# A change to a kernel

A Trainium2 kernel in raw Bass. Each change is traced through the code before it is run; then its result is given, and at the end why.

## The inputs

The reference program's inputs, by name, type and shape:

~~~text
L0_attn_x: float32 [1, 2048, 128]
L0_attn_Wq: float32 [16, 128, 64]
L0_attn_Wk: float32 [16, 128, 64]
L0_attn_Wv: float32 [16, 128, 64]
L0_attn_Wp: float32 [1024, 128]
L0_attn_bp: float32 [128]
L0_attn_rel_table: float32 [33, 16]
L0_ffn_w_gate: float32 [352, 128]
L0_ffn_w_up: float32 [352, 128]
L0_ffn_w_down: float32 [128, 352]
~~~

## The kernel

This version passes the check below. Parts that the changes do not touch are left out, as marked.

~~~python
from contextlib import ExitStack
import concourse.bass as bass
from concourse import mybir
F32 = mybir.dt.float32
F16 = mybir.dt.float16
BF16 = mybir.dt.bfloat16
I32 = mybir.dt.int32
ALU = mybir.AluOpType
ACT = mybir.ActivationFunctionType
AX = mybir.AxisListType
RMAX = bass.bass_isa.ReduceOp.max
P = 128
T = 2048
C = 128
H = 16
D = 64
I = 352
BLOCK = 16
MAX_REL = 16
NT = T // P
NC4 = T // 512
NCH = T // 256
BAND = P + MAX_REL
VW = 2 * D + 2
BIG = 2.0 ** 100
MASK = -(2.0 ** 64)
LINE = 2 * P + MAX_REL
EPS = 1e-5
GROUPS = []
# ... lines 30 to 33 left out
NG = len(GROUPS)
LAST_GROUP = [max(g for g in range(NG) if GROUPS[g][0] == c) for c in range(NCH)]
def group_columns(g):
    _, tiles = GROUPS[g]
    return tiles[-1][1] + tiles[-1][2]
def band_regions(g):
    c, tiles = GROUPS[g]
    out = []
    for j, col, _ in tiles:
        if j == 2 * c:
            out.append((col, BAND, 0))
        if j == 2 * c + 1:
            out.append((col, P, 0))
        if j == 2 * c - 1:
            out.append((col, MAX_REL, P))
    return out
BANDED = [g for g in range(NG) if band_regions(g)]
def banded_through(g):
    return sum(1 for x in BANDED if x <= g)
def max_items(tiles):
    items = [([(i, 512 * n, 512, 0)], [4 * i + n]) for i in tiles for n in range((i + 1) // 4)]
    items += [([(i, 512 * ((i + 1) // 4), 384, 0)], [4 * i + (i + 1) // 4]) for i in tiles if i % 4 == 2]
    for keys in (256, 128):
        pair = [i for i in tiles if (i + 1) % 4 == keys // P]
        items.append(([(i, 512 * ((i + 1) // 4), keys, keys * n) for n, i in enumerate(pair)],
                      [4 * i + (i + 1) // 4 for i in pair]))
    return items
NM0 = len(max_items(range(NT // 2)))
MAX_ITEMS = max_items(range(NT // 2)) + max_items(range(NT // 2, NT))
NM = len(MAX_ITEMS)
assert NM % 2 == 0
HI_LAG, LO_LAG, LAG = 1, 2, 4
NR = 4
MAX_AT = 2
SPLIT_SLOT = 12
PEEL = 7
BANK_USES = {1: ("proj", 1, 3), 4: ("mb", 0, 2), 6: ("mb", 0, 3), 10: ("mb", 1, 0), 11: ("mb", 1, 1),
             14: ("proj", 2, 0), 18: ("proj", 2, 1), 19: ("proj", 2, 2)}
ODD_USES = {7: ("tr", 0, 0), 13: ("tr", 0, 1), 16: ("tr", 0, 2)}
EVEN_USES = {5: ("tr", -1, 3), 7: ("v", 2, 0), 9: ("v", 2, 1), 13: ("v", 2, 2), 16: ("v", 2, 3)}
FIRST_HEAD = {**BANK_USES, **EVEN_USES, 4: (None, 0, 0), 0: ("proj", 1, 0), 1: ("proj", 1, 1), 2: ("proj", 1, 2),
              3: ("proj", 1, 3), 5: ("mb", 0, 2), 6: ("mb", 0, 3)}
ITEM_COUNTS = [2, 1, 2, 1, 1, 2, 2, 2, 2, 3, 2, 2, 1, 2, 2, 2, 1, 2, 2, 2]
ITEMS_AT = [list(range(sum(ITEM_COUNTS[:k]), sum(ITEM_COUNTS[:k + 1]))) for k in range(NG)]
assert sum(ITEM_COUNTS) == NM
FIRST_COUNTS = [6, 5, 5, 5, 5] + [2] * 5 + [2, 2, 3, 2, 2, 2, 2, 3, 2, 2]
assert sum(FIRST_COUNTS[:5]) == NM - NM0 and sum(FIRST_COUNTS[5:]) == sum(ITEM_COUNTS[:NG - MAX_AT])
def slot_items(u, heads):
    h, s = divmod(u, NG)
    if h == 0:
        a = sum(FIRST_COUNTS[:s]) + NM0
        return [divmod(n, NM) for n in range(a, a + FIRST_COUNTS[s])]
    head = h if s < MAX_AT else h + 1
    return [(head, n) for n in ITEMS_AT[(s - MAX_AT) % NG]] if head < heads else []
LAST_FIRST_USE = ("mb", 0, 1)
def bank_use(u, heads=10 ** 9):
    h, s = divmod(u, NG)
    uses = FIRST_HEAD if h == 0 else {**BANK_USES, **(ODD_USES if h % 2 else EVEN_USES)}
    kind, dh, c = uses.get(s, (None, 0, 0))
    hh = h + dh
    if kind is None or hh < 0 or hh >= heads:
        return None
    return kind, hh, c
def use_before(u, heads):
    u -= 1
    while u >= 0 and not bank_use(u, heads):
        u -= 1
    return bank_use(u, heads) if u >= 0 else LAST_FIRST_USE
def layer_kernel(nc, x, wq, wk, wv, wp, bp, rel_table, w_gate, w_up, w_down, out):
    band_dram = nc.dram_tensor("band_scratch", (2, H, LINE), F32, kind="Internal").ap()
    with ExitStack() as ctx:
        def sb(name, shape, dt=F32):
            return ctx.enter_context(nc.sbuf_tensor(name, shape, dt))
        def pb(name, cols):
            return ctx.enter_context(nc.psum_tensor(name, [P, cols], F32))
        def sem(name):
            return ctx.enter_context(nc.semaphore(name))
        st = [pb("scoresT0", 1024), pb("scoresT1", 1024)]
        mx = pb("max_scores", 1024)
        ov = pb("out_acc", 512)
        misc = pb("misc", 512)
        xb = sb("x_tokens", [P, NT, C])
        xt = sb("x_channels", [P, T])
        vo = sb("v_then_out", [P, H, NT * VW // 2])
        v16 = vo[:].rearrange("p h n -> p (h n)").bitcast(F16).rearrange("p (n w) -> p n w", w=VW)
        bias_keys = sb("bias_keys", [P, H, BAND])
        bias_max = sb("bias_max", [P, H, BAND], BF16)
        wqk = [sb(f"wqk{p}", [P, P]) for p in range(2)]
        w_units = sb("w_units", [P, P])
        w_scaled = sb("w_scaled", [P, P])
        w16 = sb("w_parts", [P, 2, 2, P], F16)
        x16 = sb("x_parts", [P, 2, T], F16)
        vs = [sb(f"v_head{p}", [P, NT * VW], F16) for p in range(2)]
        t_hi = sb("qk_hi", [P, T], F16)
        t_lo = sb("qk_lo", [P, T], F16)
        ops = sb("score_operands", [P, 8, T], F16)
        ma = [ops[:, p, :] for p in (0, 1)]
        sa = [ops[:, 2 + p, :] for p in (0, 1)]
        mb = [ops[:, 4 + p, :] for p in (0, 1)]
        sc = [ops[:, 6 + p, :] for p in (0, 1)]
        pr = sb("probs", [P, NR, 1024])
        pp = sb("probs_parts", [P, 8, 1024], F16)
        ph = [pp[:, b, :] for b in range(4)]
        pl = [pp[:, 4 + b, :] for b in range(4)]
        on = sb("out_pair", [P, NT, P])
        mxp = sb("max_parts", [P, NT, 4])
        mxt = sb("max_tiles", [P, NT])
        m16 = sb("max16", [P, NT], F16)
        mx_top = sb("mx_top", [P, 1])
        rden = sb("rden", [P, 2])
        id32 = sb("id32", [P, P])
        id16 = sb("id16", [P, P], F16)
        idb = sb("idb", [P, P], BF16)
        table = sb("table", [P, H])
        pick = sb("pick", [P, 2 * MAX_REL])
        stat = sb("stat", [P, 9])
        big = sb("largest", [P, 9])
        k8 = sb("scales", [P, 22])
        wv16 = sb("wv_parts", [P, 2, H * D], F16)
        wraw, wgu = xt[:, 0:6 * C + I], xt[:, 6 * C + I:6 * C + 3 * I]
        late = 6 * C + 3 * I
# ... lines 155 to 187 left out
        v_bank = [st[0][:, 0:512], st[0][:, 512:1024], st[1][:, 0:512], st[1][:, 512:1024]]
        first_bank = [mx[:, 0:512], mx[:, 512:1024], ov[:, 0:512], misc[:, 0:512]]
        def ot(pair):
            v = vo[:].rearrange("p (q two) n -> p q (two n)", two=2)
            return v[:, bass.ds(pair, 1), 0:T].rearrange("p q n -> p (q n)")
# ... lines 193 to 205 left out
        w_mul, w_high, w_low = sem("w_mul"), sem("w_high"), sem("w_low")
        w_place = sem("w_place")
        w_units_ready, x_high, x_low = sem("w_units_ready"), sem("x_high"), sem("x_low")
        w_loaded = [sem("w_loaded0"), sem("w_loaded1")]
        v_loaded = [sem("v_loaded0"), sem("v_loaded1")]
        proj_ready, qk_hi, qk_lo = sem("proj_ready"), sem("qk_hi_done"), sem("qk_lo_done")
        shuf = [sem(f"shuffled{c}") for c in range(2)]
        mx_filled, mx_reduced, m16_ready = sem("mx_filled"), sem("mx_reduced"), sem("m16_ready")
        mxt_ready = sem("mxt_ready")
        mb_ready, mb_done = sem("mb_ready"), sem("mb_done")
        st_ready, exp_done, hi_done, lo_done = sem("st_ready"), sem("exp_done"), sem("hi_done"), sem("lo_done")
        pv_done, rden_ready, norm_done = sem("pv_done"), sem("rden_ready"), sem("norm_done")
        tr_ready, tr_done = sem("tr_ready"), sem("tr_done")
        out_sem = sem("out_sem")
        y_ps, y_sb, yt_ps, res_rd, var_rd, std_rd = (sem(n) for n in ("y_ps", "y_sb", "yt_ps", "res_rd", "var_rd", "std_rd"))
        hround, hround_pool, z_rd = sem("hround"), sem("hround_pool"), sem("z_rd")
        xq_rd, xqt_ps, xqt_rd, gu_ps, silu_rd, hid_rd, hscale_rd, ha_rd, hr_rd, hq_rd, hqt_ps, hqt_rd, z_ps, fin_rd = (
            sem(n) for n in ("xq_rd", "xqt_ps", "xqt_rd", "gu_ps", "silu_rd", "hid_rd", "hscale_rd", "ha_rd", "hr_rd",
                             "hq_rd", "hqt_ps", "hqt_rd", "z_ps", "fin_rd"))
        def at(i, h, per, k):
            return i * (2 * per) + (h * per + k)
        def held(eng, value):
            if not isinstance(value, int):
                eng.compute_val(value)
            return value
        def load_w(sp, i, h):
            p = h % 2
            for n, w in enumerate((wq, wk)):
                src = w[bass.ds(i * 2 + h, 1), :, :].rearrange("o c d -> (o c) d")
                sp.dma_start(wqk[p][:, D * n:D * n + D], src).then_inc(w_loaded[p], 16)
        def shuffle(sp, i, h, half):
            p = h % 2
            parts = held(sp, at(i, h, NC4, 2 * half + 2))
            free = held(sp, at(i, h - 1, NG, 0)) if h >= 2 else 0
            cols = slice(1024 * half, 1024 * half + 1024)
            sp.wait_ge(qk_lo, parts)
            if h >= 2:
                sp.wait_ge(st_ready, free)
            both = ops[0:D, 2 + p:8:4, cols]
            sp.dma_start(both, t_hi[D:P, cols].rearrange("p (o n) -> p o n", o=1).to_broadcast([D, 2, 1024]))\
                .then_inc(shuf[half], 16)
            for dst, src in ((ma[p][0:D], t_hi[0:D]), (ma[p][D:P], t_hi[0:D]), (sa[p][D:P], t_lo[D:P]),
                             (mb[p][0:D], t_lo[0:D])):
                sp.dma_start(dst[:, cols], src[:, cols]).then_inc(shuf[half], 16)
        def load_v(sp, i, h):
            p = h % 2
            sp.wait_ge(v_lo, NC4 * (i + h // 2 + 1))
            if h >= 2:
                sp.wait_ge(pv_done, at(i, h - 1, NG, 0))
            pair = v16[:, NT * (h - p):NT * (h - p) + 2 * NT, :].rearrange("p (t two) w -> p t two w", two=2)
            sp.dma_start(vs[p][:].rearrange("p (t w) -> p t w", w=VW), pair[:, :, p, :]).then_inc(v_loaded[p], 16)
        def fetch(sp, i, h, more=True):
            shuffle(sp, i, h, 0)
            if more:
                if h == 1:
                    sp.wait_ge(proj_ready, NC4)
                else:
                    sp.wait_ge(w_low, at(i, h - 1, 1, 0))
                load_w(sp, i, h + 1)
            shuffle(sp, i, h, 1)
            load_v(sp, i, h)
        def misc_free(pe, i, event):
            kind, h, c = event
            if kind == "proj":
                pe.wait_ge(qk_lo, at(i, h, NC4, c + 1))
            elif kind == "mb":
                pe.wait_ge(mb_done, at(i, h, NC4, c + 1))
            elif kind == "v":
                pe.wait_ge(v_lo, (i + h // 2) * NC4 + c + 1)
            else:
                pe.wait_ge(tr_done, i * NC4 + ((h - 1) // 2 * NC4 + c + 1))
        def project(pe, i, h, c):
            p = h % 2
            cols = slice(512 * c, 512 * c + 512)
            if h == 0:
                pe.wait_ge(w_loaded[0], 32)
                pe.matmul(first_bank[c], wqk[0][:], xt[:, cols], start=True, stop=True).then_inc(proj_ready, 1)
                return
            pe.wait_ge(w_low, at(i, h, 1, 0))
            for n, (a, b) in enumerate(((0, 0), (0, 1), (1, 0))):
                last = pe.matmul(misc[:, 0:512], w16[:, p, a, :], x16[:, b, cols], start=(n == 0), stop=(n == 2))
            last.then_inc(proj_ready, 1)
        def project_v(pe, i, h, c, bank=None):
            bank = misc[:, 0:512] if bank is None else bank
            q = i + h // 2
            for n in range(4):
                t = slice((4 * c + n) * P, (4 * c + n) * P + P)
                for k, (a, b) in enumerate(((0, 0), (0, 1), (1, 0))):
                    last = pe.matmul(bank[:, P * n:P * n + P], x16[:, a, t], wv16[:, b, P * q:P * q + P],
                                     start=(k == 0), stop=(k == 2))
            last.then_inc(v_ready, 1)
        def max_fill(pe, i, h, n):
            p = h % 2
            segs, _ = MAX_ITEMS[n]
            pe.wait_ge(shuf[0 if n < NM0 else 1], i * 160 + 80 * (h + 1))
            if h or n >= 2:
                pe.wait_ge(mx_reduced, at(i, h, NM, n - 1))
            bank = mx[:, 512 * (n % 2):512 * (n % 2) + 512]
            for t, key, keys, col in segs:
                end = (t + 1) * P
                own = key <= t * P < key + keys
                beside = not own and key <= t * P - MAX_REL < key + keys
                last = pe.matmul(bank[:, col:col + keys], ma[p][:, t * P:t * P + P], sa[p][:, key:key + keys],
                                 start=True, stop=not (own or beside))
                if own:
                    a = max(key, t * P - MAX_REL) if t else 0
                    b0 = a - (t * P - MAX_REL)
                    last = pe.matmul(bank[:, col + a - key:col + end - key], idb[:],
                                     bias_max[:, bass.ds(i * 2 + h, 1), b0:BAND].rearrange("p o n -> p (o n)"),
                                     start=False, stop=True)
                if beside:
                    a = t * P - MAX_REL
                    last = pe.matmul(bank[:, col + a - key:col + keys], idb[:],
                                     bias_max[:, bass.ds(i * 2 + h, 1), 0:MAX_REL].rearrange("p o n -> p (o n)"),
                                     start=False, stop=True)
            last.then_inc(mx_filled, 1)
        def spread_max(pe, i, h, c):
            pe.wait_ge(m16_ready, at(i, h, 2, c // 2 + 1))
            for n in range(4):
                t = 4 * c + n
                last = pe.matmul(misc[:, P * n:P * n + P], m16[:, t:t + 1].to_broadcast([P, P]), id16[:],
                                 start=True, stop=True)
            last.then_inc(mb_ready, 1)
        def scores(pe, i, h, g):
            p, b = h % 2, g % 2
            c, tiles = GROUPS[g]
            if h or g >= 2:
                pe.wait_ge(exp_done, at(i, h, NG, g - 1))
            pe.wait_ge(mb_done, at(i, h, NC4, c // 2 + 1))
            for j, col, w in tiles:
                q0 = 256 * c + 256 - w
                o = st[b][:, col:col + w]
                keys = slice(j * P, j * P + P)
                pe.matmul(o, sa[p][:, keys], ma[p][:, q0:q0 + w], start=True, stop=False)
                last = pe.matmul(o, sc[p][:, keys], mb[p][:, q0:q0 + w], start=False, stop=True)
            last.then_inc(st_ready, 1)
        def weigh(pe, i, h, g):
            p, b = h % 2, g % 4
            c, tiles = GROUPS[g]
            first = g == 0 or GROUPS[g - 1][0] != c
            if first:
                pe.wait_ge(v_loaded[p], i * 16 + (h // 2 + 1) * 16)
                if h or c:
                    pe.wait_ge(norm_done, at(i, h, NCH, c))
            pe.wait_ge(lo_done, at(i, h, NG, g + 1))
            start = first
            for j, col, w in tiles:
                v_hi1 = vs[p][:, j * VW:j * VW + D + 1]
                v_low = vs[p][:, j * VW + D + 1:j * VW + 2 * D + 1]
                for n in range(w // P):
                    a = n + 2 - w // P
                    o = ov[:, a * (D + 1):a * (D + 1) + D + 1]
                    end = j == 2 * c + a
                    pe.matmul(o, ph[b][:, col + P * n:col + P * n + P], v_hi1, start=start, stop=False,
                              skip_group_check=True)
                    start = False
                    pe.matmul(o, pl[b][:, col + P * n:col + P * n + P], v_hi1, start=False, stop=end,
                              skip_group_check=True)
                    last = pe.matmul(o[:, 0:D], ph[b][:, col + P * n:col + P * n + P], v_low, start=False, stop=end,
                                     skip_group_check=True)
            last.then_inc(pv_done, 1)
        def turn_out(pe, i, h, c):
            pe.wait_ge(norm_done, at(i, h, NCH, 2 * c + 2))
            for n in range(4):
                last = pe.transpose(misc[:, P * n:P * n + P], on[:, 4 * c + n, :], id32[:])
            last.then_inc(tr_ready, 1)
        def qk_high(act, i, h, c):
            act.wait_ge(proj_ready, at(i, h, NC4, c + 1))
            if h:
                act.wait_ge(shuf[c // 2], i * 160 + 80 * h)
            act.activation(t_hi[:, 512 * c:512 * c + 512], misc[:, 0:512] if h else first_bank[c], ACT.Copy,
                           scale=s_p if h else s_q).then_inc(qk_hi, 1)
        V_SCALE = 2.0 ** -15 / C
        def v_high(act, i, h, c, bank=None):
            bank = misc[:, 0:512] if bank is None else bank
            q = i + h // 2
            act.wait_ge(v_ready, NC4 * q + c + 1)
            n = 2 * (NT * q + 4 * c)
            act.activation(v16[:, n:n + 8, 0:D], bank.rearrange("p (n d) -> p n d", d=D), ACT.Copy, scale=V_SCALE).then_inc(v_hi, 1)
        def v_low(v, i, h, c, bank=None):
            bank = misc[:, 0:512] if bank is None else bank
            q = i + h // 2
            v.wait_ge(v_hi, NC4 * q + c + 1)
            n = 2 * (NT * q + 4 * c)
            v.scalar_tensor_tensor(v16[:, n:n + 8, D + 1:2 * D + 1], bank.rearrange("p (n d) -> p n d", d=D), V_SCALE,
                                   v16[:, n:n + 8, 0:D], ALU.mult, ALU.subtract).then_inc(v_lo, 1)
        def keep_max(v, i, h, c):
            v.wait_ge(mb_ready, at(i, h, NC4, c + 1))
            if h:
                v.wait_ge(st_ready, at(i, h - 1, NG, 1))
            v.tensor_copy(mb[h % 2][D:P, 512 * c:512 * c + 512], misc[D:P, 0:512]).then_inc(mb_done, 1)
        def keep_out(v, i, h, c):
            v.wait_ge(tr_ready, i * NC4 + ((h - 1) // 2 * NC4 + c + 1))
            v.tensor_copy(ot(i + (h - 1) // 2)[:, 512 * c:512 * c + 512], misc[:, 0:512]).then_inc(tr_done, 1)
        def add_bands(v, i, h, g):
            v.wait_ge(st_ready, at(i, h, NG, g + 1))
            bias = bias_keys[:, bass.ds(i * 2 + h, 1), :]
            own = [col for col, n, b0 in band_regions(g) if b0 == 0]
            beside = [col for col, n, b0 in band_regions(g) if b0 == P]
            for col in beside:
                s = st[g % 2][:, col:col + MAX_REL]
                last = v.tensor_tensor(s, s, bias[:, :, P:BAND].rearrange("p o n -> p (o n)"), ALU.add)
            if own:
                s = st[g % 2][:, own[0]:own[0] + 512].rearrange("p (o n) -> p o n", o=2)[:, :, 0:BAND]
                last = v.tensor_tensor(s, s, bias.to_broadcast([P, 2, BAND]), ALU.add)
            last.then_inc(band_done, 1)
        def exps(act, i, h, g):
            if g in BANDED:
                act.wait_ge(band_done, at(i, h, len(BANDED), banded_through(g)))
            else:
                act.wait_ge(st_ready, at(i, h, NG, g + 1))
            if h or g >= NR:
                act.wait_ge(lo_done, at(i, h, NG, g - NR + 1))
            n = group_columns(g)
            act.activation(pr[:, g % NR, 0:n], st[g % 2][:, 0:n], ACT.Exp, scale=exp_scale).then_inc(exp_done, 1)
        def prob_high(act, i, h, g):
            act.wait_ge(exp_done, at(i, h, NG, g + 1))
            if h or g >= 4:
                act.wait_ge(pv_done, at(i, h, NG, g - 3))
            n = group_columns(g)
            act.activation(ph[g % 4][:, 0:n], pr[:, g % NR, 0:n], ACT.Copy).then_inc(hi_done, 1)
# ... lines 427 to 440 left out
        def prob_low(pool, i, h, g):
            pool.wait_ge(hi_done, at(i, h, NG, g + 1))
            n = group_columns(g)
            pool.tensor_tensor(pl[g % 4][:, 0:n], pr[:, g % NR, 0:n], ph[g % 4][:, 0:n], ALU.subtract).then_inc(lo_done, 1)
        def qk_low(v, i, h, c):
            v.wait_ge(qk_hi, at(i, h, NC4, c + 1))
            cols = slice(512 * c, 512 * c + 512)
            v.scalar_tensor_tensor(t_lo[:, cols], misc[:, 0:512] if h else first_bank[c], s_p if h else s_q, t_hi[:, cols], ALU.mult, ALU.subtract)\
                .then_inc(qk_lo, 1)
        def max_reduce(v, i, h, n):
            segs, outs = MAX_ITEMS[n]
            v.wait_ge(mx_filled, at(i, h, NM, n + 1))
            keys, a = segs[0][2], 512 * (n % 2)
            flat = mxp[:].rearrange("p t n -> p (t n)")
            if len(segs) == 1:
                dst, src = flat[:, outs[0]:outs[0] + 1], mx[:, a:a + keys]
            else:
                dst = flat[:, outs[0]:outs[1] + 1:outs[1] - outs[0]]
                src = mx[:, a:a + 2 * keys].rearrange("p (s k) -> p s k", k=keys)
            v.tensor_reduce(dst, src, AX.X, ALU.max).then_inc(mx_reduced, 1)
        def max_combine(v, i, h, half):
            rows = slice(NT // 2 * half, NT // 2 * half + NT // 2)
            v.wait_ge(mx_reduced, at(i, h, NM, NM if half else NM0))
            v.tensor_reduce(mxt[:, rows], mxp[:, rows, :], AX.X, ALU.max).then_inc(mxt_ready, 1)
            v.wait_ge(mxt_ready, at(i, h, 2, half + 1))
            if h:
                v.wait_ge(mb_ready, at(i, h - 1, NC4, 2 * half + 2))
            v.tensor_scalar(m16[:, rows], mxt[:, rows], 2.0 ** -21, None, ALU.mult, ALU.max, accum_out=mx_top[:]).then_inc(m16_ready, 1)
        def normalise(v, i, h, c):
            v.wait_ge(pv_done, at(i, h, NG, LAST_GROUP[c] + 1))
            o = ov[:, 0:2 * (D + 1)].rearrange("p (a d) -> p a d", a=2)
            if h or c:
                v.wait_ge(norm_done, at(i, h, NCH, c))
            v.reciprocal(rden[:].rearrange("p (a o) -> p a o", o=1), o[:, :, D:D + 1]).then_inc(rden_ready, 1)
            v.wait_ge(rden_ready, at(i, h, NCH, c + 1))
            if h >= 2:
                v.wait_ge(tr_ready, i * NC4 + ((h - 2) // 2 * NC4 + c // 2 + 1))
            v.scalar_tensor_tensor(on[:, 2 * c:2 * c + 2, D * (h % 2):D * (h % 2) + D], o[:, :, 0:D], un_v,
                                   rden[:].rearrange("p (a o) -> p a o", o=1).to_broadcast([P, 2, D]),
                                   ALU.mult, ALU.mult).then_inc(norm_done, 1)
        def lagged(u, lag):
            return divmod(u - lag, NG)
        def slot(engine, eng, i, u, begin=0, end=10 ** 9):
# ... lines 484 to 486 left out
            old = lambda lag: begin <= u - lag < end
            use = bank_use(u, heads)
            items = slot_items(u, heads)
            if engine == "pe":
                if here:
                    scores(eng, i, h, s)
                for head, n in items[:1]:
                    max_fill(eng, i, head, n)
                if use:
                    misc_free(eng, i, use_before(u, heads))
                    {"proj": project, "mb": spread_max, "tr": turn_out, "v": project_v}[use[0]](eng, i, use[1], use[2])
                if old(LAG):
                    weigh(eng, i, *lagged(u, LAG))
                for head, n in items[1:]:
                    max_fill(eng, i, head, n)
            elif engine == "act":
                if here:
                    exps(eng, i, h, s)
                if use and use[0] in ("proj", "v"):
                    {"proj": qk_high, "v": v_high}[use[0]](eng, i, use[1], use[2])
                if old(HI_LAG):
                    prob_high(eng, i, *lagged(u, HI_LAG))
            elif engine == "pool":
                if old(LO_LAG):
                    prob_low(eng, i, *lagged(u, LO_LAG))
                if s == SPLIT_SLOT and h + 2 < heads:
                    split_w(eng, i, h + 2)
            elif engine == "dve":
# ... lines 515 to 518 left out
                if old(LAG) and (u - LAG) % NG in LAST_GROUP:
                    hh, g = lagged(u, LAG)
                    normalise(eng, i, hh, LAST_GROUP.index(g))
                for head, n in items[1:]:
                    max_reduce(eng, i, head, n)
                for head, n in items:
                    if n in (NM0 - 1, NM - 1):
                        max_combine(eng, i, head, n // (NM - 1))
                if use:
                    {"proj": qk_low, "mb": keep_max, "tr": keep_out, "v": v_low}[use[0]](eng, i, use[1], use[2])
        def beside_last_head(engine, eng, u):
            if engine == "dve" and NG + 1 <= u < NG + 21:
                part, step = divmod(u - NG - 1, 10)
                cols = slice(0, 6 * C) if part == 0 else slice(6 * C, 6 * C + I)
                if part == step == 0:
                    eng.wait_ge(t_in, 16 * 7)
                    eng.wait_ge(st_ready, (H - 1) * NG)
                else:
                    eng.wait_ge(wquant, 10 * part + step)
                fp4_step(eng, wraw[:, cols], wraw[:, cols], wa, wb, cols.stop - cols.start, step).then_inc(wquant, 1)
            first = 2 * NG - H // 2 + 1
            if engine == "pe" and first <= u <= 2 * NG:
                if u == first:
                    eng.wait_ge(tr_done, (H // 2 - 1) * NC4 + 1)
                    eng.wait_ge(mx_reduced, H * NM)
                attend(eng, 0, mx[:, 0:512], u - first, u - first + 1)
            if engine == "act" and u == 2 * NG + 1:
                keep_y(eng, 0, mx[:, 0:512])
            if engine == "pe" and 2 * NG + 2 <= u <= 2 * NG + 4:
                turn_weights(eng, u - 2 * NG - 2)
            if engine == "act" and 2 * NG + 2 <= u <= 2 * NG + 4:
                keep_weights(eng, u - 2 * NG - 2)
        def attend(pe, c, bank, first=0, end=H // 2):
            for k in range(first, end):
                last = pe.matmul(bank, wp_sb[:, k, :],
                                 vo[:].rearrange("p (a two) n -> p a (two n)", two=2)[:, k, 512 * c:512 * c + 512],
                                 start=(k == 0), stop=(k == H // 2 - 1))
            if end == H // 2:
                last.then_inc(y_ps, 1)
        def keep_y(act, c, bank):
            act.wait_ge(y_ps, c + 1)
            if c:
                act.wait_ge(yt_ps, c)
            act.activation(yt, bank, ACT.Copy).then_inc(y_sb, 1)
        WEIGHT_BANK = (512, 0, 512)
# ... lines 564 to 578 left out
        def keep_weights(act, n):
            act.wait_ge(wt_ready, n + 1)
            a = WEIGHT_BANK[n]
            if n < 2:
                act.activation(wgu[:, I * n:I * n + I], mx[:, a:a + I], ACT.Copy).then_inc(wt_done, 1)
            else:
                act.activation(wd[:, 0:2, :].rearrange("p k c -> p (k c)"), mx[:, a:a + 2 * C], ACT.Copy)
                act.activation(wd[0:I - 2 * P, 2, :], mx[0:I - 2 * P, a + 2 * C:a + 3 * C], ACT.Copy).then_inc(wt_done, 1)
        def steps(engine, eng):
            for u in range(H * NG + 6):
                slot(engine, eng, 0, u, begin=0, end=H * NG)
                if u >= (H - 2) * NG + PEEL:
                    beside_last_head(engine, eng, u - (H - 2) * NG)
        def fp4_step(v, src, dst, a, b, n, step):
            scales = amax[:, 0:n // BLOCK], qscale[:, 0:n // BLOCK], qinv[:, 0:n // BLOCK]
            if step < 4:
                return fp4_scale_step(v, src, *scales, n, step)
            if step == 4:
                return fp4_divide(v, src, a, scales[2], n)
            if step < 9:
                return fp4_round_step(v, a, b, n, step - 5)
            return fp4_multiply(v, a, dst, scales[1], n)
        def blocks(t, n):
            return t[:, 0:n].rearrange("p (b e) -> p b e", e=BLOCK)
        def wide(t, n):
            return t.rearrange("p (b o) -> p b o", o=1).to_broadcast([P, n // BLOCK, BLOCK])
        def fp4_scales(v, src, most, scale, inverse, n, link):
            for step in range(4):
                link(fp4_scale_step(v, src, most, scale, inverse, n, step))
        def fp4_scale_step(v, src, most, scale, inverse, n, step):
            if step == 0:
                return v.tensor_reduce(most, blocks(src, n), AX.X, ALU.max, apply_absolute_value=True)
            if step == 1:
                return v.tensor_scalar(scale, most, 1.0 / 6.0, 1e-12, ALU.mult, ALU.max)
            if step == 2:
                return v.reciprocal(most, scale)
            return v.tensor_scalar(inverse, most, 1.0 - 2.0 ** -22, None, ALU.mult)
        def fp4_divide(eng, src, a, inverse, n):
            return eng.tensor_tensor(blocks(a, n), blocks(src, n), wide(inverse, n), ALU.mult)
        def fp4_round(v, a, b, n, link):
            for step in range(4):
                link(fp4_round_step(v, a, b, n, step))
        def fp4_round_step(v, a, b, n, step):
            a, b = a[:, 0:n], b[:, 0:n]
            if step == 0:
                return v.tensor_scalar(b.bitcast(I32), a.bitcast(I32), 0x7F800000, None, ALU.bitwise_and)
            if step == 1:
                return v.tensor_scalar(b, b, 1.0, 1.5 * 2.0 ** 22, ALU.max, ALU.mult)
            return v.tensor_tensor(a, a, b, ALU.add if step == 2 else ALU.subtract)
        def fp4_multiply(eng, a, dst, scale, n):
            return eng.tensor_tensor(blocks(dst, n), blocks(a, n), wide(scale, n), ALU.mult)
        NH = 2 * I
        def tile_pair(t, k):
            return t[:, NH * k:NH * k + NH]
        def half_scale(t, k):
            return t[:, NH // BLOCK * k:NH // BLOCK * (k + 1)]
        STAT_SET, PICK_SET, IDS_SET, ROWS_SET, MAX_SET, V_SET = 2, 7, 12, 10, 13, 17
# ... lines 636 to 638 left out
        def _(sp):
# ... lines 640 to 647 left out
            sp.dma_start(wv_sb.rearrange("c (h d) -> c h d", h=H), wv.rearrange("h c d -> c h d")).then_inc(wv_in, 16)
            load_w(sp, 0, 1)
            sp.wait_ge(band_out, 16)
            for s, dst, done in ((1, bands_in.rearrange("p (h c) -> p h c", h=H), band_in), (0, keys_in_sb.rearrange("p (h c) -> p h c", h=H), keys_in)):
                line = bass.AP(tensor=band_dram.tensor, offset=s * H * LINE, ap=[[1, P], [LINE, H], [1, BAND]])
                sp.dma_start(dst, line).then_inc(done, 16)
            shuffle(sp, 0, 0, 0)
            shuffle(sp, 0, 0, 1)
            load_v(sp, 0, 0)
            fetch(sp, 0, 1)
            sp.wait_ge(w_place, 1)
            for n, w in enumerate((w_gate, w_up)):
                for t in range(3):
                    rows = min(P, I - P * t)
                    sp.dma_start(wraw[0:rows, C * (3 * n + t):C * (3 * n + t) + C], w[P * t:P * t + rows, :]).then_inc(t_in, 16)
            sp.dma_start(wraw[:, 6 * C:6 * C + I], w_down).then_inc(t_in, 16)
            for h in range(2, H):
                fetch(sp, 0, h, more=h + 1 < H)
            o = out[0].rearrange("(q t p) c -> q p t c", p=P, t=4)
            for c in range(NC4):
                sp.wait_ge(fin_rd, c + 1)
                sp.dma_start(o[c], res2.rearrange("p (t c) -> p t c", t=4)).then_inc(out_sem, 16)
            sp.wait_ge(out_sem, 16 * NC4)
        @block.gpsimd
        def _(pool):
            pool.memset(id32[:], 0.0).then_inc(consts, 1)
            pool.memset(stat[:], 0.0).then_inc(consts, 1)
            pool.memset(pick[:], 0.0).then_inc(consts, 1)
# ... lines 676 to 690 left out
            pool.tensor_copy(idb[:], id32[:]).then_inc(consts, 1)
            pool.tensor_copy(id16[:], id32[:]).then_inc(consts, 1)
            pool.memset(mxp[:], -BIG).then_inc(consts, 1)
            for p in range(2):
# ... lines 695 to 704 left out
            pool.wait_ge(small_in, 32)
            pool.tensor_tensor(xb[:], xb[:], bp_sb[:].rearrange("p (o c) -> p o c", o=1).to_broadcast([P, NT, C]),
                               ALU.add).then_inc(xbp_ready, 1)
            pool.wait_ge(proj_ready, NC4)
# ... lines 709 to 726 left out
        def _(act):
            act.dma_start(table[0:2 * MAX_REL + 1, :], rel_table).then_inc(table_in, 16)
            for c in range(NC4):
                act.wait_ge(xt_ready, c + 1)
                act.activation(xt[:, 512 * c:512 * c + 512], st[c % 2][:, 0:512], ACT.Copy).then_inc(xt_done, 1)
            act.dma_start(bp_sb[:], bp.rearrange("(o c) -> o c", o=1).to_broadcast([P, C])).then_inc(small_in, 16)
            act.dma_start(wp_sb[:], wp.rearrange("(q p) c -> p q c", p=P)).then_inc(small_in, 16)
            act.wait_ge(scales_ready, 1)
# ... lines 735 to 754 left out
            def root():
                roots[0] += 1
                act.wait_ge(var_rd, roots[0])
                act.activation(rstd[:], ve[:], ACT.Sqrt).then_inc(std_rd, 1)
            def silu(c, t):
                act.wait_ge(gu_ps, 4 * c + t + 1)
                if c:
                    act.wait_ge(ha_rd, 2 * c - 1 + t // 2)
                act.activation(hid[:, I * t:I * t + I], st[t % 2][:, 0:I], ACT.Silu).then_inc(silu_rd, 1)
            def keep_hid(c, k):
                act.wait_ge(hqt_ps, 2 * c + k + 1)
                if c and k == 0:
                    act.wait_ge(z_ps, c)
                for n in range(2):
                    act.activation(hqt[:, 512 * n + 256 * k:512 * n + 256 * k + 256], mx[:, 256 * n:256 * n + 256], ACT.Copy)
                act.activation(hqt[0:rest, 1024 + 256 * k:1024 + 256 * k + 256], mx[0:rest, 512:768], ACT.Copy)\
                    .then_inc(hqt_rd, 1)
            rest = I - 2 * P
            for c in range(NC4 + 2):
                if c < NC4:
# ... lines 775 to 777 left out
                    act.wait_ge(xqt_ps, c + 1)
                    act.activation(xqt, misc[:, 0:512], ACT.Copy).then_inc(xqt_rd, 1)
                if c >= 2:
                    root()
# ... lines 782 to 792 left out
        def _(pe):
            pe.wait_ge(consts, PICK_SET)
            pe.wait_ge(table_in, 16)
            pe.matmul(misc[0:H, 0:2 * MAX_REL], table[0:2 * MAX_REL + 1, :], pick[0:2 * MAX_REL + 1, :],
                      start=True, stop=True).then_inc(band_ps, 1)
            for c in range(NC4):
                pe.wait_ge(x_in[c], 16)
# ... lines 800 to 805 left out
            for c in range(NC4):
                pe.wait_ge(xt_done, c + 1)
                project(pe, 0, 0, c)
            pe.wait_ge(x_low, 1)
            pe.wait_ge(wv_low, 1)
            for c in range(NC4):
                project_v(pe, 0, 0, c, v_bank[c])
            pe.wait_ge(consts, IDS_SET)
            pe.wait_ge(bmax_ready, 1)
            pe.wait_ge(qk_lo, NC4)
            for n in range(NM0):
                max_fill(pe, 0, 0, n)
            for c in range(2):
                if c:
                    misc_free(pe, 0, ("mb", 0, c - 1))
                spread_max(pe, 0, 0, c)
            pe.wait_ge(v_lo, NC4)
            steps("pe", pe)
            pe.wait_ge(exp_done, H * NG)
            pe.wait_ge(tr_done, H // 2 * NC4)
            pe.wait_ge(norm_done, H * NCH)
            def turn_y(c):
                pe.wait_ge(y_sb, c + 1)
                if c:
                    pe.wait_ge(res_rd, c)
                    pe.wait_ge(xqt_rd, c)
                for n in range(4):
                    last = pe.transpose(misc[:, P * n:P * n + P], yt[:, P * n:P * n + P], id32[:])
                last.then_inc(yt_ps, 1)
            def gate_up(c, t):
                b = st[t % 2]
                if t == 0:
                    pe.wait_ge(y_sb, min(c + 2, NC4))
                if 4 * c + t >= 2:
                    pe.wait_ge(hid_rd, 4 * c + t - 1)
                pe.matmul(b[:, 0:I], xqt[:, P * t:P * t + P], wgu[:, 0:I], start=True, stop=True)
                pe.matmul(b[:, 512:512 + I], xqt[:, P * t:P * t + P], wgu[:, I:2 * I], start=True, stop=True)\
                    .then_inc(gu_ps, 1)
            def turn_hid(c, k):
                pe.wait_ge(hq_rd, 2 * c + k + 1)
                if k or c:
                    pe.wait_ge(hqt_rd, 2 * c + k)
                for n in range(3):
                    rows = min(P, I - P * n)
                    for t in range(2):
                        a = I * (2 * k + t) + P * n
                        last = pe.transpose(mx[0:rows, 256 * n + P * t:256 * n + P * t + P], hq[:, a:a + rows], id32[:])
                last.then_inc(hqt_ps, 1)
            turn_y(0)
            pe.wait_ge(wt_done, 3)
            for c in range(NC4 + 1):
# ... lines 857 to 860 left out
                if c < NC4:
                    pe.wait_ge(xq_rd, c + 1)
                    for n in range(4):
                        last = pe.transpose(misc[:, P * n:P * n + P], xq[:, P * n:P * n + P], id32[:])
                    last.then_inc(xqt_ps, 1)
                    pe.wait_ge(xqt_rd, c + 1)
# ... lines 867 to 887 left out
        def _(v):
            n_links = [0]
            def link(ins):
                n_links[0] += 1
                ins.then_inc(dve, 1)
                v.wait_ge(dve, n_links[0])
# ... lines 894 to 898 left out
            v.tensor_reduce(stat[0:2 * MAX_REL + 1, 7:8], table[0:2 * MAX_REL + 1, :], AX.X, ALU.max,
                            apply_absolute_value=True).then_inc(stat_ready, 1)
            for c in range(NC4):
                v.wait_ge(x_in[c], 16)
                v.tensor_reduce(stat[:, c:c + 1], xb[:, 4 * c:4 * c + 4, :].rearrange("p t c -> p (t c)"), AX.X, ALU.max,
                                apply_absolute_value=True).then_inc(stat_ready, 1)
            v.wait_ge(w_in, 32)
            v.tensor_reduce(stat[:, 5:6], wq_all, AX.X, ALU.max, apply_absolute_value=True).then_inc(stat_ready, 1)
            v.tensor_reduce(stat[:, 6:7], wk_all, AX.X, ALU.max, apply_absolute_value=True).then_inc(stat_ready, 1)
            v.wait_ge(wv_in, 16)
            v.tensor_reduce(stat[:, 8:9], wv_sb, AX.X, ALU.max, apply_absolute_value=True).then_inc(stat_ready, 1)
            v.wait_ge(big_ready, 1)
            floor, bound, inv = k8[:, 5:6], k8[:, 6:8], k8[:, 8:10]
            top_x, top_v = tops[:, 0:1], tops[:, 4:5]
            link(v.tensor_reduce(big[:, 4:5], big[:, 0:4], AX.X, ALU.max))
            link(v.tensor_scalar(tops, big[:, 4:9], 1e-30, None, ALU.max))
            link(v.tensor_scalar(floor, tops[:, 3:4], 2.0 / C, 1.0 / C, ALU.mult, ALU.max))
            link(v.scalar_tensor_tensor(bound, tops[:, 1:3], top_x, floor.to_broadcast([P, 2]), ALU.mult, ALU.max))
            link(v.reciprocal(inv, bound))
            link(v.tensor_scalar(s_q[0:D], inv[0:D, 0:1], 2.0 ** 15 / C, None, ALU.mult))
            link(v.tensor_scalar(s_q[D:P], inv[D:P, 1:2], 2.0 ** 15 / C, None, ALU.mult))
            v.sem_inc(scales_ready, 1)
            link(v.reciprocal(units, tops))
            link(v.tensor_scalar(units, units, 2.0 ** 15, None, ALU.mult))
            v.sem_inc(units_ready, 1)
            link(v.scalar_tensor_tensor(f_scale, inv[:, 0:1], D ** 0.5 * (2.0 ** 15 / C) ** 2, inv[:, 1:2],
# ... lines 925 to 929 left out
            for n in range(2):
                link(v.tensor_scalar(w_units[:, D * n:D * n + D], pick[:, 0:1].to_broadcast([P, D]), 0.0, units[:, n + 1:n + 2],
                                     ALU.mult, ALU.add))
                link(v.scalar_tensor_tensor(s_p[D * n:D * n + D], tops[D * n:D * n + D, n + 1:n + 2], 2.0 ** -30,
# ... lines 934 to 937 left out
            for c in range(NC4):
                qk_low(v, 0, 0, c)
            v.wait_ge(x_high, 1)
            v.scalar_tensor_tensor(x16[:, 1, :], xt[:], s_x, x16[:, 0, :], ALU.mult, ALU.subtract).then_inc(x_low, 1)
            v.wait_ge(wv_high, 1)
            v.scalar_tensor_tensor(wv16[:, 1, :], wv_sb, s_w, wv16[:, 0, :], ALU.mult, ALU.subtract).then_inc(wv_low, 1)
            v.wait_ge(consts, V_SET)
            for c in range(NC4):
                v_low(v, 0, 0, c, v_bank[c])
            for n in range(NM0):
                max_reduce(v, 0, 0, n)
            max_combine(v, 0, 0, 0)
            for c in range(2):
                keep_max(v, 0, 0, c)
            v.wait_ge(bkey_ready, 1)
            steps("dve", v)
            v.wait_ge(tr_done, H // 2 * NC4)
            v.wait_ge(pv_done, H * NG)
            norms = [0]
            def norm(src, dst):
                norms[0] += 1
                for t in range(4):
                    last = v.bn_stats(bn[:, t, :], src[:, C * t:C * t + C])
# ... lines 961 to 963 left out
                link(last)
                link(v.tensor_scalar(ve[:], mv[:, :, 1], EPS, None, ALU.add))
                v.reciprocal(ve[:], ve[:]).then_inc(var_rd, 1)
                v.wait_ge(std_rd, norms[0])
# ... lines 968 to 972 left out
            for c in range(NC4 + 2):
                if c > 2:
                    v.wait_ge(fin_rd, c - 2)
                if c < NC4:
                    x1 = xb[:, 4 * c:4 * c + 4, :].rearrange("p t c -> p (t c)")
                    v.wait_ge(yt_ps, c + 1)
                    v.tensor_tensor(res, misc[:, 0:512], x1, ALU.add).then_inc(res_rd, 1)
                    v.wait_ge(res_rd, c + 1)
                    link(norm(res, x1))
# ... lines 982 to 1014 left out
_INS = ['L0_attn_x', 'L0_attn_Wq', 'L0_attn_Wk', 'L0_attn_Wv', 'L0_attn_Wp', 'L0_attn_bp', 'L0_attn_rel_table',
        'L0_ffn_w_gate', 'L0_ffn_w_up', 'L0_ffn_w_down']
_OUTS = [((1, T, C), 'float32')]
def kernel(**inputs):
# ... lines 1019 to 1024 left out
    for name in _INS:
        a = _np.ascontiguousarray(inputs[name])
        arrays[f"in_{name}_dram"] = a
        args.append(nc.dram_tensor(f"in_{name}_dram", a.shape, _mybir.dt.from_np(a.dtype), kind="ExternalInput").ap())
    for i, (shape, dtype) in enumerate(_OUTS):
        dt = _mybir.dt.from_np(_np.dtype(dtype))
        args.append(nc.dram_tensor(f"out_{i}_dram", shape, dt, kind="ExternalOutput").ap())
# ... lines 1032 to 1036 left out
~~~

## The check

Each version is built for the chip and then run in the instruction-level simulator with its race detector on. The run must end, and the outputs must be finite and agree with the reference within bounds. A version can fail by a data race, a semaphore race, a deadlock, NaN or inf, wrong values, a read of memory that it has not written, or a refusal by the build. The simulator fills memory that was never written with NaN and refuses most reads of bytes that still belong to an earlier tile.

## Change 1, to the kernel above

~~~diff
--- before.py
+++ after.py
@@ -64,19 +64,18 @@
 assert NM % 2 == 0
 HI_LAG, LO_LAG, LAG = 1, 2, 4
 NR = 4
-MAX_AT = 2
+MAX_AT = 1
 SPLIT_SLOT = 12
 PEEL = 7
-BANK_USES = {1: ("proj", 1, 3), 4: ("mb", 0, 2), 6: ("mb", 0, 3), 10: ("mb", 1, 0), 11: ("mb", 1, 1),
-             14: ("proj", 2, 0), 18: ("proj", 2, 1), 19: ("proj", 2, 2)}
+BANK_USES = {1: ("proj", 1, 3), 2: ("mt", 0, 1), 10: ("mt", 1, 0), 14: ("proj", 2, 0), 18: ("proj", 2, 1), 19: ("proj", 2, 2)}
 ODD_USES = {7: ("tr", 0, 0), 13: ("tr", 0, 1), 16: ("tr", 0, 2)}
 EVEN_USES = {5: ("tr", -1, 3), 7: ("v", 2, 0), 9: ("v", 2, 1), 13: ("v", 2, 2), 16: ("v", 2, 3)}
-FIRST_HEAD = {**BANK_USES, **EVEN_USES, 4: (None, 0, 0), 0: ("proj", 1, 0), 1: ("proj", 1, 1), 2: ("proj", 1, 2),
-              3: ("proj", 1, 3), 5: ("mb", 0, 2), 6: ("mb", 0, 3)}
+FIRST_HEAD = {**BANK_USES, **EVEN_USES, 0: ("proj", 1, 0), 1: ("proj", 1, 1), 2: ("proj", 1, 2),
+              3: ("proj", 1, 3), 5: ("mt", 0, 1)}
 ITEM_COUNTS = [2, 1, 2, 1, 1, 2, 2, 2, 2, 3, 2, 2, 1, 2, 2, 2, 1, 2, 2, 2]
 ITEMS_AT = [list(range(sum(ITEM_COUNTS[:k]), sum(ITEM_COUNTS[:k + 1]))) for k in range(NG)]
 assert sum(ITEM_COUNTS) == NM
-FIRST_COUNTS = [6, 5, 5, 5, 5] + [2] * 5 + [2, 2, 3, 2, 2, 2, 2, 3, 2, 2]
+FIRST_COUNTS = [6, 5, 5, 5, 5] + [2] * 5 + [2, 3, 3, 2, 2, 2, 3, 3, 2, 2]
 assert sum(FIRST_COUNTS[:5]) == NM - NM0 and sum(FIRST_COUNTS[5:]) == sum(ITEM_COUNTS[:NG - MAX_AT])
 def slot_items(u, heads):
     h, s = divmod(u, NG)
@@ -85,7 +84,7 @@
         return [divmod(n, NM) for n in range(a, a + FIRST_COUNTS[s])]
     head = h if s < MAX_AT else h + 1
     return [(head, n) for n in ITEMS_AT[(s - MAX_AT) % NG]] if head < heads else []
-LAST_FIRST_USE = ("mb", 0, 1)
+LAST_FIRST_USE = ("mt", 0, 0)
 def bank_use(u, heads=10 ** 9):
     h, s = divmod(u, NG)
     uses = FIRST_HEAD if h == 0 else {**BANK_USES, **(ODD_USES if h % 2 else EVEN_USES)}
@@ -100,6 +99,7 @@
         u -= 1
     return bank_use(u, heads) if u >= 0 else LAST_FIRST_USE
 def layer_kernel(nc, x, wq, wk, wv, wp, bp, rel_table, w_gate, w_up, w_down, out):
+    max_dram = nc.dram_tensor("max_scratch", (2, T), F16, kind="Internal").ap()
     band_dram = nc.dram_tensor("band_scratch", (2, H, LINE), F32, kind="Internal").ap()
     with ExitStack() as ctx:
         def sb(name, shape, dt=F32):
@@ -139,6 +139,7 @@
         mxp = sb("max_parts", [P, NT, 4])
         mxt = sb("max_tiles", [P, NT])
         m16 = sb("max16", [P, NT], F16)
+        m_rows = sb("max_rows", [NT // 2, 2, P], F16)
         mx_top = sb("mx_top", [P, 1])
         rden = sb("rden", [P, 2])
         id32 = sb("id32", [P, P])
@@ -212,7 +213,8 @@
         shuf = [sem(f"shuffled{c}") for c in range(2)]
         mx_filled, mx_reduced, m16_ready = sem("mx_filled"), sem("mx_reduced"), sem("m16_ready")
         mxt_ready = sem("mxt_ready")
-        mb_ready, mb_done = sem("mb_ready"), sem("mb_done")
+        mt_ready, mt_done = sem("mt_ready"), sem("mt_done")
+        max_out, mb_done = ([sem(f"{n}{half}") for half in range(2)] for n in ("max_out", "mb_done"))
         st_ready, exp_done, hi_done, lo_done = sem("st_ready"), sem("exp_done"), sem("hi_done"), sem("lo_done")
         pv_done, rden_ready, norm_done = sem("pv_done"), sem("rden_ready"), sem("norm_done")
         tr_ready, tr_done = sem("tr_ready"), sem("tr_done")
@@ -247,6 +249,16 @@
             for dst, src in ((ma[p][0:D], t_hi[0:D]), (ma[p][D:P], t_hi[0:D]), (sa[p][D:P], t_lo[D:P]),
                              (mb[p][0:D], t_lo[0:D])):
                 sp.dma_start(dst[:, cols], src[:, cols]).then_inc(shuf[half], 16)
+        def write_max(sp, i, h, half):
+            sp.wait_ge(mt_done, at(i, h, 2, half + 1))
+            row = max_dram[h % 2, 1024 * half:1024 * half + 1024].rearrange("(t p) -> t p", p=P)
+            sp.dma_start(row, m_rows[:, half, :]).then_inc(max_out[half], 16)
+        def spread_max(sp, i, h, half):
+            sp.wait_ge(max_out[half], 16 * (2 * i + h + 1))
+            if h:
+                sp.wait_ge(st_ready, at(i, h - 1, NG, 1))
+            row = max_dram[h % 2:h % 2 + 1, 1024 * half:1024 * half + 1024]
+            sp.dma_start(mb[h % 2][D:P, 1024 * half:1024 * half + 1024], row.to_broadcast([D, 1024])).then_inc(mb_done[half], 16)
         def load_v(sp, i, h):
             p = h % 2
             sp.wait_ge(v_lo, NC4 * (i + h // 2 + 1))
@@ -256,6 +268,8 @@
             sp.dma_start(vs[p][:].rearrange("p (t w) -> p t w", w=VW), pair[:, :, p, :]).then_inc(v_loaded[p], 16)
         def fetch(sp, i, h, more=True):
             shuffle(sp, i, h, 0)
+            write_max(sp, i, h - 1, 1)
+            spread_max(sp, i, h - 1, 1)
             if more:
                 if h == 1:
                     sp.wait_ge(proj_ready, NC4)
@@ -264,12 +278,14 @@
                 load_w(sp, i, h + 1)
             shuffle(sp, i, h, 1)
             load_v(sp, i, h)
+            write_max(sp, i, h, 0)
+            spread_max(sp, i, h, 0)
         def misc_free(pe, i, event):
             kind, h, c = event
             if kind == "proj":
                 pe.wait_ge(qk_lo, at(i, h, NC4, c + 1))
-            elif kind == "mb":
-                pe.wait_ge(mb_done, at(i, h, NC4, c + 1))
+            elif kind == "mt":
+                pe.wait_ge(mt_done, at(i, h, 2, c + 1))
             elif kind == "v":
                 pe.wait_ge(v_lo, (i + h // 2) * NC4 + c + 1)
             else:
@@ -319,19 +335,16 @@
                                      bias_max[:, bass.ds(i * 2 + h, 1), 0:MAX_REL].rearrange("p o n -> p (o n)"),
                                      start=False, stop=True)
             last.then_inc(mx_filled, 1)
-        def spread_max(pe, i, h, c):
-            pe.wait_ge(m16_ready, at(i, h, 2, c // 2 + 1))
-            for n in range(4):
-                t = 4 * c + n
-                last = pe.matmul(misc[:, P * n:P * n + P], m16[:, t:t + 1].to_broadcast([P, P]), id16[:],
-                                 start=True, stop=True)
-            last.then_inc(mb_ready, 1)
+        def turn_max(pe, i, h, half):
+            pe.wait_ge(m16_ready, at(i, h, 2, half + 1))
+            pe.matmul(misc[0:NT // 2, 0:P], m16[:, NT // 2 * half:NT // 2 * half + NT // 2], id16[:],
+                      start=True, stop=True).then_inc(mt_ready, 1)
         def scores(pe, i, h, g):
             p, b = h % 2, g % 2
             c, tiles = GROUPS[g]
             if h or g >= 2:
                 pe.wait_ge(exp_done, at(i, h, NG, g - 1))
-            pe.wait_ge(mb_done, at(i, h, NC4, c // 2 + 1))
+            pe.wait_ge(mb_done[c // 4], 16 * (2 * i + h + 1))
             for j, col, w in tiles:
                 q0 = 256 * c + 256 - w
                 o = st[b][:, col:col + w]
@@ -389,11 +402,11 @@
             n = 2 * (NT * q + 4 * c)
             v.scalar_tensor_tensor(v16[:, n:n + 8, D + 1:2 * D + 1], bank.rearrange("p (n d) -> p n d", d=D), V_SCALE,
                                    v16[:, n:n + 8, 0:D], ALU.mult, ALU.subtract).then_inc(v_lo, 1)
-        def keep_max(v, i, h, c):
-            v.wait_ge(mb_ready, at(i, h, NC4, c + 1))
+        def keep_max(v, i, h, half):
+            v.wait_ge(mt_ready, at(i, h, 2, half + 1))
             if h:
-                v.wait_ge(st_ready, at(i, h - 1, NG, 1))
-            v.tensor_copy(mb[h % 2][D:P, 512 * c:512 * c + 512], misc[D:P, 0:512]).then_inc(mb_done, 1)
+                v.wait_ge(max_out[half], 16 * (2 * i + h))
+            v.tensor_copy(m_rows[:, half, :], misc[0:NT // 2, 0:P]).then_inc(mt_done, 1)
         def keep_out(v, i, h, c):
             v.wait_ge(tr_ready, i * NC4 + ((h - 1) // 2 * NC4 + c + 1))
             v.tensor_copy(ot(i + (h - 1) // 2)[:, 512 * c:512 * c + 512], misc[:, 0:512]).then_inc(tr_done, 1)
@@ -464,7 +477,7 @@
             v.tensor_reduce(mxt[:, rows], mxp[:, rows, :], AX.X, ALU.max).then_inc(mxt_ready, 1)
             v.wait_ge(mxt_ready, at(i, h, 2, half + 1))
             if h:
-                v.wait_ge(mb_ready, at(i, h - 1, NC4, 2 * half + 2))
+                v.wait_ge(mt_ready, at(i, h - 1, 2, half + 1))
             v.tensor_scalar(m16[:, rows], mxt[:, rows], 2.0 ** -21, None, ALU.mult, ALU.max, accum_out=mx_top[:]).then_inc(m16_ready, 1)
         def normalise(v, i, h, c):
             v.wait_ge(pv_done, at(i, h, NG, LAST_GROUP[c] + 1))
@@ -494,7 +507,7 @@
                     max_fill(eng, i, head, n)
                 if use:
                     misc_free(eng, i, use_before(u, heads))
-                    {"proj": project, "mb": spread_max, "tr": turn_out, "v": project_v}[use[0]](eng, i, use[1], use[2])
+                    {"proj": project, "mt": turn_max, "tr": turn_out, "v": project_v}[use[0]](eng, i, use[1], use[2])
                 if old(LAG):
                     weigh(eng, i, *lagged(u, LAG))
                 for head, n in items[1:]:
@@ -525,7 +538,7 @@
                     if n in (NM0 - 1, NM - 1):
                         max_combine(eng, i, head, n // (NM - 1))
                 if use:
-                    {"proj": qk_low, "mb": keep_max, "tr": keep_out, "v": v_low}[use[0]](eng, i, use[1], use[2])
+                    {"proj": qk_low, "mt": keep_max, "tr": keep_out, "v": v_low}[use[0]](eng, i, use[1], use[2])
         def beside_last_head(engine, eng, u):
             if engine == "dve" and NG + 1 <= u < NG + 21:
                 part, step = divmod(u - NG - 1, 10)
@@ -654,6 +667,8 @@
             shuffle(sp, 0, 0, 0)
             shuffle(sp, 0, 0, 1)
             load_v(sp, 0, 0)
+            write_max(sp, 0, 0, 0)
+            spread_max(sp, 0, 0, 0)
             fetch(sp, 0, 1)
             sp.wait_ge(w_place, 1)
             for n, w in enumerate((w_gate, w_up)):
@@ -663,6 +678,8 @@
             sp.dma_start(wraw[:, 6 * C:6 * C + I], w_down).then_inc(t_in, 16)
             for h in range(2, H):
                 fetch(sp, 0, h, more=h + 1 < H)
+            write_max(sp, 0, H - 1, 1)
+            spread_max(sp, 0, H - 1, 1)
             o = out[0].rearrange("(q t p) c -> q p t c", p=P, t=4)
             for c in range(NC4):
                 sp.wait_ge(fin_rd, c + 1)
@@ -815,10 +832,7 @@
             pe.wait_ge(qk_lo, NC4)
             for n in range(NM0):
                 max_fill(pe, 0, 0, n)
-            for c in range(2):
-                if c:
-                    misc_free(pe, 0, ("mb", 0, c - 1))
-                spread_max(pe, 0, 0, c)
+            turn_max(pe, 0, 0, 0)
             pe.wait_ge(v_lo, NC4)
             steps("pe", pe)
             pe.wait_ge(exp_done, H * NG)
@@ -947,8 +961,7 @@
             for n in range(NM0):
                 max_reduce(v, 0, 0, n)
             max_combine(v, 0, 0, 0)
-            for c in range(2):
-                keep_max(v, 0, 0, c)
+            keep_max(v, 0, 0, 0)
             v.wait_ge(bkey_ready, 1)
             steps("dve", v)
             v.wait_ge(tr_done, H // 2 * NC4)
~~~

### Trace

**1. Hunks in order.**
- Schedule: `MAX_AT` 2 to 1. The four `mb` uses of `misc` per head become two `mt` uses, at slots 10 and 2 (slot 5 in the first head). `FIRST_COUNTS` changes.
- `LAST_FIRST_USE` becomes `("mt", 0, 0)`.
- New DRAM `max_scratch` (2, 2048) F16. New SBUF `m_rows` [8, 2, 128] F16.
- Semaphores `mt_ready`, `mt_done`, `max_out[2]`, `mb_done[2]` replace `mb_ready`, `mb_done`.
- SP gains `write_max` and `spread_max`, placed in the prelude, in `fetch` and after the last `fetch`.
- `misc_free` gets an `mt` branch. PE `spread_max` becomes `turn_max`. `scores` waits on `mb_done[c // 4]`.
- `keep_max` copies `misc[0:8, 0:128]` to `m_rows`. `max_combine` waits on `mt_ready`. Dispatch tables and both preludes follow.

**2. Counts.** Tiles 0 to 7 give 6+2+1+1 = 10 items, so NM0 = 10. Tiles 8 to 15 give 22+2+1+1 = 26, so NM = 36. `ITEM_COUNTS` sums to 36, and to 34 over its first 19. `FIRST_COUNTS[:5]` = 26. The rest is 10 + (2+3+3+2+2+2+3+3+2+2 = 24) = 34, with 20 entries in all. The asserts hold.

**3. Is each `turn_max` placed after its combine?** Head 0: items 10..35 fill slots 0 to 4, so `max_combine(0, 1)` runs in slot 4 and `mt 0,1` in slot 5. Head 1 items 0..9 run in slots 5 to 9, and `mt 1,0` is slot 10. For h >= 1, slot 0 takes `ITEMS_AT[19]` = items 34, 35, and `mt 0,1` is slot 2. The next head's item 9 lies in `ITEMS_AT[6]`, slot 7, before slot 10. At u = 320, `head` is 16 and the list is empty. The `mt` use at 322 has hh = 16 and drops out, while `tr` of head 15 at 325 stays. These uses assume `heads` is H; the defining line in `slot` is left out.

**4. Values.** `turn_max` computes lhsT.T @ rhs with m16 [128, 8] and identity [128, 128], giving out[t, q] = m16[q, t] in [8, 128]. `write_max` places it at 1024*half + 128*t + p, which is the query index. The broadcast to `mb[D:P]` reproduces what the former matmul delivered in those columns. The PSUM values are already F16-exact, so the copy to `m_rows` loses nothing. Every operand is legal: TensorE writes fp32 PSUM, VectorE reads it into SBUF, and the DMAs touch only SBUF and DRAM.

**5. `misc` ownership.** Slot 0 waits `mt_done >= 1` through `LAST_FIRST_USE`. After head 0's slot 5, slot 7 waits `mt_done >= 2`. After slot 10 it is 3, and after head 1's slot 2 it is 4. Turns go (0,0), (0,1), (1,0), (1,1), matching `at(i, h, 2, half + 1)`. In the prelude, `qk_lo >= 4` precedes `turn_max`. No two owners overlap.

**6. m16 and m_rows reuse.** `max_combine(h, half)` waits for `mt_ready` = 2(h-1)+half+1, which is exactly the matmul that read that half for head h-1. `keep_max` waits `max_out[half] >= 16*h`, so write h-1 has read `m_rows`. That also means only one DMA at a time increments each `max_out`.

**7. Can SP block the others in head 0?** SP runs `shuffle(0,*)`, `load_v(0)`, `write_max(0,0)` (`mt_done` 1, DVE prelude), `spread_max(0,0)`, then `shuffle(1,0)` (`qk_lo` 6, slot 1), then `write_max(0,1)` waiting for `mt_done` 2. That last needs PE and DVE to finish slot 5. Slot 5 fills head 1 items 0 and 1, which need from SP only `shuf[0] >= 160`, already issued. Groups per c are 1,1,2,2,3,3,4,4, so c = 4 begins at g = 6. Slot 5's scores use `mb_done[0]`, and slot 6 is the first to wait on `mb_done[1]`. SP sends that immediately after `mt_done` 2. `shuffle(1,1)` follows and is first needed by head 1 item 10, in slot 10. `load_w(2)` precedes `split_w` at slot 12. No cycle.

**8. Middle trip, h = 2.** `shuffle(2,0)` needs `qk_lo` 10 (u = 18) and `st_ready` 20 (u = 19). PE wants `shuf[0] >= 240` at u = 21. Then `write_max(1,1)` needs u = 22, and `scores(1,6)` at u = 26 needs its result. `shuffle(2,1)` needs `qk_lo` 12 (u = 21), and the first user is item 10 at u = 27. `load_v(2)` needs `pv_done` 20, from u = 23. `write_max(2,0)` needs u = 30, and its reader is u = 40. Each wait is met by earlier slots. The last trip: `write_max(15,1)` is fed at u = 302 and read at u = 306. The interiors of `split_w` and some DVE `slot` lines are left out.

**9. Does `scores` lose protection with the DVE-side `mb_done`?** It also needs `ma`, `sa`, `sc` and `mb[0:D]`. PE itself waits `shuf[0]` in the prelude fills and `shuf[1]` in slot 0's item 10. For head h, item 10 is filled in head h-1. c < 4 reads only keys and queries below 1024. Ordering stands on PE's own waits.

**10. WAR on `mb[D:P]`.** `spread_max` on SP waits `st_ready >= 20(h-1)+1`, so every scores matmul of head h-2 is complete. The new DMA and the shuffle DMAs hit different partitions (64..127 against 0..63) of `mb`.

**11. DRAM scratch: is row h%2 overwritten while head h-2's broadcast still reads it?** `write_max` has no direct wait on `mb_done`, and DMAs on one queue are unordered (the Trainium skill's DMA page, on two DMAs through the same engine). The chain is: `spread_max(h-2, half)` increments `mb_done[half]`, `scores(h-2)` on PE waits for it, PE later issues `turn_max(h, half)`, then `mt_ready`, `keep_max`, `mt_done`, `write_max`. Closed. Read after write is covered by the wait on `max_out[half] >= 16*(h+1)`, the full count.

**12. Can `mb_done[half]` be met by mixed increments?** `spread_max(h+1, half)` depends on `turn_max(h+1, half)`. PE issues that at slot 10 of head h for half 0, after `scores(h,0)` waited 16(h+1). For half 1 it comes after `scores(h,6)`. Only one DMA per semaphore is in flight.

**13. Tail overlays.** `beside_last_head` starts DVE work at head 15 slot 1 after `st_ready >= 300`. Scores of head 14 had waited both `mb_done`, so no broadcast into `mb[0]` is pending. Where `wa` and `wb` lie is left out.

**14. Space.** Printed SBUF tensors come to about 204,108 bytes per partition. `m_rows` adds 512, giving 204,620 of about 212,800. `wp_sb` (4,096) and `bp_sb` (512) raise that to 209,228, leaving about 3,600. The remaining left-out names prevent a full total. Four more semaphores stay under the 256 on the core, of which some are reserved.

**15. Weighing.** No fault was found. The riskiest new access is `write_max` into a scratch row still being read by the older broadcast, which `pe.wait_ge(mb_done[c // 4], ...)` before the later `turn_max` closes. The next risk is SP holding back `shuffle(h,1)`, and the slot numbers clear it. Residual doubt is space and hidden lines. The forecast is a pass.

Verdict before the run: it passes the check (chance of passing: 85 in 100).

### Result

The version passed the check. It also gave the right result on a Trainium2 chip.

## Why change 1 passed

A near version deadlocked:

~~~text
DeadlockException: Deadlock detected!
simulate(): machine quiescent with 33 timeline(s) still parked — deadlock:
  core 0 I-108: parked on SemWait { wait: SyncWait { sync_type: semaphore, id: 157, ant_name: Some("mt_done"), wait_mode: sem_ge_imm, wait_value: Some(3), wait_reg: None }, receive_overhead_ns: 0 }
  core 0 I-1586: parked on SemWait { wait: SyncWait { sync_type: semaphore, id: 123, ant_name: Some("band_done"), wait_mode: sem_ge_imm, wait_value: Some(12), wait_reg: None }, receive_overhead_ns: 4 }
[cut]
~~~

From that version to this one:

~~~diff
--- before.py
+++ after.py
@@ -65,8 +65,8 @@
 HI_LAG, LO_LAG, LAG = 1, 2, 4
 NR = 4
-MAX_AT = 2
+MAX_AT = 1
 SPLIT_SLOT = 12
 PEEL = 7
-BANK_USES = {1: ("proj", 1, 3), 2: ("mt", 0, 1), 9: ("mt", 1, 0), 14: ("proj", 2, 0), 18: ("proj", 2, 1), 19: ("proj", 2, 2)}
+BANK_USES = {1: ("proj", 1, 3), 2: ("mt", 0, 1), 10: ("mt", 1, 0), 14: ("proj", 2, 0), 18: ("proj", 2, 1), 19: ("proj", 2, 2)}
 ODD_USES = {7: ("tr", 0, 0), 13: ("tr", 0, 1), 16: ("tr", 0, 2)}
 EVEN_USES = {5: ("tr", -1, 3), 7: ("v", 2, 0), 9: ("v", 2, 1), 13: ("v", 2, 2), 16: ("v", 2, 3)}
@@ -76,5 +76,5 @@
 ITEMS_AT = [list(range(sum(ITEM_COUNTS[:k]), sum(ITEM_COUNTS[:k + 1]))) for k in range(NG)]
 assert sum(ITEM_COUNTS) == NM
-FIRST_COUNTS = [6, 5, 5, 5, 5] + [2] * 5 + [2, 2, 3, 2, 2, 2, 2, 3, 2, 2]
+FIRST_COUNTS = [6, 5, 5, 5, 5] + [2] * 5 + [2, 3, 3, 2, 2, 2, 3, 3, 2, 2]
 assert sum(FIRST_COUNTS[:5]) == NM - NM0 and sum(FIRST_COUNTS[5:]) == sum(ITEM_COUNTS[:NG - MAX_AT])
 def slot_items(u, heads):
~~~

The easiest place to break was the slot table. `FIRST_HEAD = {**BANK_USES, **EVEN_USES, ...}` and the merge in `bank_use` let a later dict silently replace an equal key.

In the near version `BANK_USES` has `9: ("mt", 1, 0)`, while `EVEN_USES` has `9: ("v", 2, 1)`. In head 0, slot 9 is therefore only a `v` use, so neither `turn_max` nor `keep_max` runs for head 1, half 0. SP's `write_max` for that half waits for `at(0, 1, 2, 1)` = 3, the printed `mt_done` wait, which nothing can meet. `mb_done[0]` stays at 16, so head 1's `scores` parks on 32. The `band_done` 12 wait is likely ACT's `exps` for head 1, group 0. That needs 11 banded groups per head, which the left-out `GROUPS` lines do not show.

The passing version uses `10: ("mt", 1, 0)`. Key 10 is in neither `ODD_USES` nor `EVEN_USES`. Slot 10 also follows item 9: slot 9 in head 0, slot 7 later. Key 5 in `FIRST_HEAD` replaces only `("tr", -1, 3)`, which has `hh < 0` in head 0.

The deciding rule, that later dict keys win, comes from the code. That moving slot 9 to 10 alone would cure the near version, with `MAX_AT` left at 2, is not run.

The trace in hindsight. The forecast was right. Step 3 decides most: it places each turn after its combine, and step 7 shows SP is fed in head 0. Neither tests whether key 10 survives the merge with `EVEN_USES` and `ODD_USES`, the point at which the near version failed. Step 3 simply takes slot 10 as issued. Steps 11 and 12 properly close the scratch-row and semaphore reuse. Step 7's "Groups per c are 1,1,2,2,3,3,4,4" rests on left-out lines, as does step 3's use of `heads`. Step 14's added tensors are also not printed. The pass settles the doubts over space and hidden lines in the simulator, and the reported chip result is right too.

To carry over. When a use moves to another slot in tables merged by dict unpacking, expand the merged table for the first, an odd and an even head, and check that every produced event still has exactly one slot, after its inputs.
